# A change to a kernel

A Trainium2 kernel in raw Bass. Each change is traced through the code before it is run; then its result is given, and at the end why.

## The inputs

From the reference program:

~~~python
kernel_name = 'mk_decoder_postln_d1_seqx_r4_4fc5f6'
~~~

The reference program's inputs, by name, type and shape:

~~~text
x: float32 [2, 512, 1024]
ctx_4096: float32 [2, 1024, 1024]
L0_attn_wq: float32 [4096, 1024]
L0_attn_wk: float32 [1024, 1024]
L0_attn_wv: float32 [1024, 1024]
L0_attn_wo: float32 [1024, 4096]
L0_xattn_x1_scale: float32 [1]
L0_xattn_x1_zp: float32 [1]
L0_xattn_x2_scale: float32 [1]
L0_xattn_x2_zp: float32 [1]
L0_ffn_w_gate: float32 [2752, 1024]
L0_ffn_w_up: float32 [2752, 1024]
L0_ffn_w_down: float32 [1024, 2752]
~~~

## The kernel

This version passes the check below. Parts that the changes do not touch are left out, as marked.

~~~python
from contextlib import ExitStack
import concourse.bass as bass
from concourse import mybir
F32 = mybir.dt.float32
F32R = mybir.dt.float32r
BF16 = mybir.dt.bfloat16
U32 = mybir.dt.uint32
U8 = mybir.dt.uint8
I32 = mybir.dt.int32
ALU = mybir.AluOpType
ACT = mybir.ActivationFunctionType
AX_X = mybir.AxisListType.X
P = 128
BATCH, SEQ, DM = 2, 512, 1024
TOK = BATCH * SEQ
TILES = TOK // P
TPB = SEQ // P
DC = DM // P
HQ, HKV, HD = 32, 8, 128
GROUP = HQ // HKV
UNITS = GROUP * BATCH
# ... lines 22 to 27 left out
HALF = 512
NH = DM // HALF
SCALE = float(HD) ** -0.5
EPS = 1e-5
# ... lines 32 to 37 stand in the diff
PA11, PS2, PA12, PS3, PS1, PA22, PS4 = range(7)
PRODUCTS = (PA11, PS2, PA12, PS3, PS1, PA22, PS4)
FIRST_ORDER = (PA11, PS1, PA12, PS2, PS3, PA22, PS4)
OPENS = (PA11, PS2, PS1, PA22)
QUADS = (HQ + 2 * HKV) // 2
KH = DC // 2
# ... lines 44 to 48 left out
EARLY_GU, EARLY_D = 2, 8
# ... lines 50 to 56 stand in the diff
    if not isinstance(count, int) or count > 0:
        engine.wait_ge(semaphore, count)
def build(nc, x_rows, x_cols, w_att, ctx_rows, x1_scale, x1_zp, x2_scale, x2_zp, w_gu, w_down, out):
    with ExitStack() as stack:
# ... lines 61 to 63 left out
        def place(name, shape, dtype, offset=None):
            size = 4 if dtype in (F32, F32R, U32) else 2 if dtype == BF16 else 1
# ... lines 66 to 87 left out
        general = place("general", [P, 1], I32)
# ... lines 89 to 191 left out
        y_sign = place("y_sign", [P, NH, HALF], F32, fast(84))
# ... lines 193 to 271 left out
        ctx_loaded = [sem("ctx_loaded0"), sem("ctx_loaded1")]
        ctx_scaled = sem("ctx_scaled")
        ctx_rounded = sem("ctx_rounded")
        ctx_quant = sem("ctx_quant")
# ... lines 276 to 294 left out
        x2_copied = sem("x2_copied")
# ... lines 296 to 367 left out
        k_rows = nc.dram_tensor("k_rows", (HKV, BATCH, P, SEQ), F32).ap()
        v_rows = nc.dram_tensor("v_rows", (HKV, BATCH, P, SEQ), F32).ap()
        q_rows = nc.dram_tensor("q_rows", (HKV, GROUP, BATCH, P, SEQ), F32).ap()
        wo_high = nc.dram_tensor("wo_high", (HKV + 1, GROUP, P, DM), F32).ap()
        wo_low = nc.dram_tensor("wo_low", (HKV + 1, GROUP, P, DM), F32).ap()
# ... lines 373 to 375 left out
            return ap[:, c, :]
# ... lines 377 to 384 stand in the diff
        BLOCKS = (PA11, PA12, PS3, PS2, PS1, PA22, PS4)
# ... lines 386 to 519 left out
        def g_operand(k):
            if k in (G1, G2):
                rows = slice(int(k == G2) * KH, (int(k == G2) + 1) * KH)
# ... lines 523 to 546 left out
        def _(sp):
# ... lines 548 to 588 left out
            def load_out(g, half):
                cols = slice(half * HALF, (half + 1) * HALF)
# ... lines 591 to 633 left out
            def slot(g, j, first, last):
                if not (last and j + 2 >= UNITS):
                    load_query(g, j + 2)
                if first and j < 6:
                    for event in SLOT_PRODUCTS[j]:
                        keep(*late_product(event))
                if j % GROUP == 0 and not (last and j):
                    load_key(g, j // GROUP + 1)
                if j % GROUP == 1 and not (last and j > GROUP):
                    load_value(g, j // GROUP + 1)
                if j == 4:
                    load_out(g, 0)
                if j == 6:
                    load_out(g, 1)
                if first and j in (4, 5):
                    sp.wait_ge(prod_done, last_product((PS1, PA22)[j - 4]))
                    for tile in range((j - 4) * TPB, (j - 3) * TPB):
                        sp.dma_start(resid[:, tile, :], x_rows[tile]).then_inc(x_loaded[j - 4], 16)
# ... lines 652 to 659 stand in the diff
                tiles_slot(g, j, first, last)
# ... lines 661 to 799 left out
        def _(pe):
# ... lines 801 to 907 left out
            def turn_values(g, b):
                pe.wait_ge(v_loaded, g * BATCH * 16 + (b * 16 + 16))
                wait(pe, p_low, g * UNITS + b * GROUP)
                for a in range(TPB):
                    last = pe.transpose(turn_ps[:, a * P:(a + 1) * P], v_raw[:, a * P:(a + 1) * P], ident[:, :])
                last.then_inc(vt_done, 1)
            def out_product(m, into, t, half):
                b, rows = t // TPB, slice(t % TPB * P, (t % TPB + 1) * P)
# ... lines 916 to 938 left out
            def out_tile(t):
                if t == TPB:
                    pe.wait_ge(o_low, HKV * UNITS)
                for half in range(NH):
                    m = OUT_BLOCKS - 2 * (TILES - t) + half
                    pe.wait_ge(y_added, m - 1)
                    out_product(m, y_ps[1 + half], t, half)
# ... lines 946 to 951 stand in the diff
                else:
# ... lines 953 to 957 left out
                if not first or j >= 1:
# ... lines 959 to 966 stand in the diff
                pe.wait_ge(merged, HKV * UNITS)
# ... lines 968 to 974 left out
            def turn_quantised(t):
                pe.wait_ge(x_quant, t + 1)
                if t == 0:
                    pe.wait_ge(p_low, HKV * UNITS)
# ... lines 979 to 982 left out
            def cross(t):
                pe.wait_ge(xq_ready, t + 1)
                if t == 0:
                    pe.wait_ge(o_low, HKV * UNITS)
# ... lines 987 to 1001 left out
            def turn_x2(t, general):
                pe.wait_ge(ln_done[1], t + 1)
                wait(pe, x2_copied, t if general else min(t, TPB))
                if not general:
                    wait(pe, x2_taken, t - TPB)
                if t == 0:
                    pe.wait_ge(sum_ready, BATCH)
                for c in range(DC):
                    last = pe.transpose(bank(2 + c // 4)[:, (c % 4) * P:(c % 4 + 1) * P],
# ... lines 1011 to 1020 stand in the diff
                    cross(i - 3)
# ... lines 1022 to 1041 left out
            with pe.Fori(1, HKV - 1) as g:
                for j in range(UNITS):
                    slot_of(g, j, False, False)
            g = HKV - 1
            for j in range(UNITS):
                slot_of(g, j, False, True)
            out_tile(2)
            turn_probs(g, 7)
            sum_context(0, 0)
# ... lines 1051 to 1062 stand in the diff
                for c in range(KH):
                    pe.matmul(dst, w[:, c * P:(c + 1) * P], chunk(xh, c), start=(start and c == 0), stop=False, skip_group_check=True)
# ... lines 1065 to 1074 left out
            def chunk_products(n, parity, loads, order):
                first = isinstance(n, int) and n == G_FIRST
                for k, m, p in order:
                    if k == G1:
                        pe.wait_ge(gq_loaded[p], loads)
# ... lines 1080 to 1122 left out
            def gate_up(pair, m):
# ... lines 1124 to 1127 left out
                rows = slice(b * SEQ, (b + 1) * SEQ)
# ... lines 1129 to 1138 left out
            def down(part, c, slot, start, stop):
                pe.wait_ge(d_low, c + (part * FC + 1))
                pe.wait_ge(inter_ready, c + (part * FC + 1))
                for t in range(TPB):
                    rows = xt_h[:, slot, t * P:(t + 1) * P]
                    for half in range(NH):
# ... lines 1145 to 1149 left out
                        cols = slice(half * HALF, (half + 1) * HALF)
                        pe.matmul(bank(t * NH + half), rows, w_h[:, slot, cols], start=start, stop=False)
                        last = pe.matmul(bank(t * NH + half), rows, w_l[:, slot, cols], start=False, stop=stop)
                    if stop:
                        last.then_inc(down_done, 1)
                if not stop:
# ... lines 1156 to 1178 stand in the diff
                left_rest(4, gq[1][:, 0, :], 3)
# ... lines 1180 to 1205 left out
                with pe.Fori(1, TILES // 2) as r:
# ... lines 1207 to 1213 stand in the diff
                pe.wait_ge(shift_ready, TILES)
# ... lines 1215 to 1231 left out
        def _(act):
# ... lines 1233 to 1277 left out
            def value_high(g, b):
                act.wait_ge(vt_done, g * BATCH + (b + 1))
                wait(act, pv_done, g * UNITS + (b - 1) * GROUP)
                act.activation(v_h[b][:, :, :], qt(turn_ps), ACT.Copy).then_inc(v_high, 1)
# ... lines 1282 to 1309 left out
            def sums_high_pair(g, j):
                n = g * UNITS + j
                par, b, h = unit(j)
                if h == 0:
                    act.wait_ge(wo_done, g * 16 + (j // GROUP - 1) * 8)
# ... lines 1315 to 1336 left out
            def scale_context(k, odd, loads):
                act.wait_ge(ctx_loaded[odd], loads * 16)
                act.activation(ctx_raw[:, :], ctx_raw[:, :], ACT.Relu,
                               bias=param(Z2), scale=param(R2)).then_inc(ctx_scaled, 1)
            def quantise_context(k, odd):
                act.wait_ge(ctx_rounded, k + 1)
                act.activation(ctx_q[:, k if isinstance(k, int) else bass.ds(k, 1), :], ctx_raw[:, :], ACT.Identity,
                               bias=param(UNROUND)).then_inc(ctx_quant, 1)
            def slot_of(g, j, first, last):
                events = SLOT_PRODUCTS[j] if first and j < 6 else ()
                def late(event):
# ... lines 1348 to 1353 stand in the diff
                    quantise_context(k, odd)
# ... lines 1355 to 1368 left out
                if j % GROUP == 2 and not (last and j > GROUP):
# ... lines 1370 to 1377 stand in the diff
                if not first:
# ... lines 1379 to 1462 left out
            def copy_turned(t):
                act.wait_ge(xq_turned, t + 1)
                wait(act, cross_done, t - 1)
                act.activation(x_qt[:, t % 2], bank(4).bitcast(BF16).rearrange("p (c q) -> p c q", c=DC),
                               ACT.Copy).then_inc(xq_ready, 1)
# ... lines 1468 to 1471 left out
            def columns_high(t):
                act.wait_ge(x2_turned, t + 1)
                if t == 0:
                    act.wait_ge(ctx_quant, BATCH * KC)
                act.activation(xt_h[:, :, t * P:(t + 1) * P], ps[:, 2:4, :].rearrange("p a (c q) -> p (a c) q", q=P),
                               ACT.Copy)
            def columns_whole(t):
                wait(act, x2_low, t)
                act.activation(x2_whole[:, :, :], ps[:, 2:4, :].rearrange("p a (c q) -> p (a c) q", q=P),
                               ACT.Copy).then_inc(x2_copied, 1)
            def left_high(t):
                act.wait_ge(x2_turned, t + 1)
                if t == 0:
                    act.wait_ge(ctx_quant, BATCH * KC)
                act.activation(xb_h[:, :, t * P:(t + 1) * P], ps[:, 2:4, :].rearrange("p a (c q) -> p (a c) q", q=P),
                               ACT.Copy)
            def left_whole(t):
                act.activation(xb_raw[:, :, t * P:(t + 1) * P], ps[:, 2:4, :].rearrange("p a (c q) -> p (a c) q", q=P),
                               ACT.Copy).then_inc(x2_copied, 1)
            def right_high(t):
                act.wait_ge(x2_turned, t + 1)
                cols = slice((t - TPB) * P, (t - TPB + 1) * P)
                act.activation(x22_h[:, :, cols], bank(3).rearrange("p (c q) -> p c q", q=P), ACT.Copy).then_inc(x22_high, 1)
            def mixed_high(t, of, to, n, made):
                cols = slice((t - TPB) * P, (t - TPB + 1) * P)
                act.wait_ge(t_made, (t - TPB) * 4 + made)
                act.activation(t_h[:, to * KH:(to + n) * KH, cols], t_f[:, of * KH:(of + n) * KH, cols], ACT.Copy).then_inc(t_high, 1)
            def keep_early(k, source):
                act.wait_ge(half_done, k + 1)
                if k == 0:
                    act.wait_ge(x_quant, TILES)
# ... lines 1503 to 1529 stand in the diff
                        root(0, i)
                    normed(1, i - 4)
                    return
                if i < TILES + 4:
# ... lines 1534 to 1540 stand in the diff
                mixed_high(t, T3L, T3H, 2, 4)
            def slot(i):
                if 4 <= i < TILES + 4:
# ... lines 1544 to 1568 stand in the diff
                act.activation(u_act[:, e, :], source, ACT.Silu, scale=param(SIZE_G128)).then_inc(u_silu, 1)
# ... lines 1570 to 1584 left out
            def early_units():
# ... lines 1586 to 1597 left out
                unit_store(C1_LEFT, 1, 1, 0)
# ... lines 1599 to 1608 stand in the diff
                act.wait_ge(g_done, g_at(n, G1))
                wait(act, u3_made, g_count(n) - 1)
                act.activation(c_p1[:, :], g_bank(parity, G1), ACT.Copy).then_inc(p1_kept, 1)
# ... lines 1612 to 1617 left out
            def chunk_units(n, parity):
                unit_size(left(n - 1), 1)
                keep_p1(n, parity)
# ... lines 1621 to 1678 left out
            def down_high(part, c, i, slot, fresh):
# ... lines 1680 to 1689 left out
                act.activation(w_h[:, slot, :], w_raw[:, i, :], ACT.Copy).then_inc(d_high, 1)
                if part == 0 and fresh:
                    act.wait_ge(inter_done, 2 * FC)
                act.activation(xt_h[:, slot, 0:SEQ], inter_g[:, c, part * SEQ:(part + 1) * SEQ], ACT.Identity,
# ... lines 1694 to 1699 left out
            def general_root(n):
                act.wait_ge(g_var, n + 1)
# ... lines 1702 to 1708 stand in the diff
                left_silu(G_FIRST, 0)
# ... lines 1710 to 1716 left out
                for t in range(TILES):
# ... lines 1718 to 1723 left out
                    if t > 0:
# ... lines 1725 to 1731 stand in the diff
                    for i in range(2):
# ... lines 1733 to 1757 left out
        def _(pool):
# ... lines 1759 to 1847 left out
            with pool.Fori(1, HKV - 1) as g:
                for j in range(UNITS):
                    slot_of(g, j, False, False)
            for j in range(UNITS):
                slot_of(HKV - 1, j, False, True)
            def quantise_rows(t):
                pool.wait_ge(x_rounded, t + 1)
                wait(pool, xq_turned, t - 1)
                pool.tensor_scalar(x_q[:, t % 2, :], x_scaled[:, t % 2, :], 1.0, -(ROUND + CENTRE), ALU.mult,
                                   ALU.add).then_inc(x_quant, 1)
            def mixed_low(t, of, to, n, high, made):
                cols = slice((t - TPB) * P, (t - TPB + 1) * P)
                pool.wait_ge(t_high, (t - TPB) * 3 + high)
                pool.wait_ge(t_made, (t - TPB) * 4 + made)
# ... lines 1862 to 1881 stand in the diff
                    t = i - 2
                    pool.wait_ge(x_scaled_done, t + 1)
                    pool.wait_ge(sum_ready, t // TPB + 1)
                    pool.tensor_tensor(resid[:, t, :], resid[:, t, :], ctx_sum[:, t // TPB, :], ALU.add).then_inc(x1_columns, 1)
                if 3 <= i < TILES + 3:
                    t = i - 3
                    pool.wait_ge(shift_ready, t + 1)
                    pool.wait_ge(x1_columns, t + 1)
                    pool.tensor_scalar(resid[:, t, :], resid[:, t, :], 1.0, shift[:, t % 2, :], ALU.mult,
                                       ALU.add).then_inc(x1_moved, 1)
            mask_probs(HKV - 1, 7)
            for i in range(2, FIRST_SLOT + 1):
                quantise_rows(i - 2)
                slot(i, False)
            def rest_of_slots(end, general):
                for i in range(FIRST_SLOT + 1, end):
                    if i < TILES + 2:
                        quantise_rows(i - 2)
                    slot(i, general)
# ... lines 1901 to 1904 left out
            def third_sum(n, parity, loads):
                pool.wait_ge(gq_loaded[parity], loads)
                if not isinstance(n, int) or n > G_FIRST + 1:
                    pool.wait_ge(g_done, g_at(n - 2, G7))
                pool.tensor_tensor(sum_of(parity, S3_SLOT), weight_quarter(parity, 0, 0), weight_quarter(parity, 1, 0),
                                   ALU.subtract).then_inc(ws_made, 1)
            def second_sum(n, parity):
# ... lines 1912 to 1914 left out
                pool.tensor_tensor(sum_of(parity, S2_SLOT), weight_quarter(parity, 1, 1), plain(sum_of(parity, S3_SLOT)),
                                   ALU.subtract).then_inc(ws_made, 1)
            def first_sum(n, parity):
                if not isinstance(n, int) or n > G_FIRST:
                    pool.wait_ge(g_done, g_at(n - 1, G5))
                pool.tensor_tensor(sum_of(parity, S1_SLOT), weight_quarter(parity, 1, 0), weight_quarter(parity, 1, 1),
                                   ALU.add).then_inc(ws_made, 1)
            def fourth_sum(n, parity):
# ... lines 1923 to 1925 left out
                pool.tensor_tensor(sum_of(parity, S4_SLOT), weight_quarter(parity, 0, 1), plain(sum_of(parity, S2_SLOT)),
                                   ALU.subtract).then_inc(ws_made, 1)
            def sums_between(n, parity, loads):
# ... lines 1929 to 1931 left out
                if loads is not None:
                    pool.wait_ge(u_signed, left(n - 1) + 1)
                    third_sum(n + 1, 1 - parity, loads)
                    pool.wait_ge(u_product, right(n - 1) + 1)
                    second_sum(n + 1, 1 - parity)
            def gate_up_low(slot, i, f):
                pool.wait_ge(f_high, f + 1)
                pool.tensor_tensor(w_l[:, slot, :], w_raw[:, i, :], w_h[:, slot, :].bitcast(F32),
                                   ALU.subtract).then_inc(f_low, 1)
            def down_low(part, c, i, slot):
                pool.wait_ge(d_high, c + (part * FC + 1))
                pool.tensor_tensor(w_l[:, slot, :], w_raw[:, i, :], w_h[:, slot, :].bitcast(F32),
# ... lines 1944 to 1950 stand in the diff
                second_sum(2, 0)
# ... lines 1952 to 1956 left out
                with pool.Fori(2, G_LAST // 2) as r:
                    for odd in range(2):
# ... lines 1959 to 1965 stand in the diff
                        gate_up_low(f, f % 2, pair * 4 + f)
# ... lines 1967 to 1976 left out
        def _(dve):
            def x_sums(i, c):
                if i == PS1:
                    dve.tensor_tensor(chunk(xf_l[PS1], c), x_raw(X12, c), x_raw(X11, c), ALU.subtract).then_inc(x_sum, 1)
                    return
                if i == PS3:
                    dve.wait_ge(x_low, x_count(X12, c))
                    dve.tensor_tensor(x_raw(X12, c), x_raw(X22, c), x_raw(X12, c), ALU.subtract).then_inc(x_sum, 1)
                if i == PS2:
                    dve.wait_ge(x_sum, KH + 3 * c + 1)
                    dve.tensor_tensor(chunk(xf_l[PS2], c), chunk(xf_l[PS3], c), x_raw(X11, c), ALU.add).then_inc(x_sum, 1)
                if i == PA22:
                    dve.wait_ge(x_sum, KH + 3 * c + 2)
                    dve.tensor_tensor(chunk(xf_l[PA22], c), x_raw(X21, c), chunk(xf_l[PS2], c), ALU.subtract).then_inc(x_sum, 1)
            def x_rest(block, c):
                h, l = x_operand(block)
                dve.wait_ge(x_high, x_count(block, c))
                dve.tensor_tensor(chunk(l, c), x_raw(block, c), plain(chunk(h, c)), ALU.subtract).then_inc(x_low, 1)
            def x_sum_rest(i, c):
                dve.wait_ge(x_high, operand_count(i, c))
                dve.tensor_tensor(chunk(xo_l[i], c), chunk(xf_l[i], c), plain(chunk(xo_h[i], c)), ALU.subtract).then_inc(x_low, 1)
# ... lines 1998 to 2055 left out
            def value_low(g, b):
                dve.wait_ge(v_high, g * BATCH + (b + 1))
                dve.tensor_tensor(v_l[b][:, :, :], qt(turn_ps), plain(v_h[b][:, :, :]), ALU.subtract).then_inc(v_low, 1)
# ... lines 2059 to 2085 left out
            def sums_low_pair(g, j):
                n = g * UNITS + j
                par, b, h = unit(j)
                for i in range(2):
                    rows = slice(i * 2 * P, (i + 1) * 2 * P)
# ... lines 2091 to 2093 left out
            def add_product(m, source, t, half):
                cols = slice(half * HALF, (half + 1) * HALF)
# ... lines 2096 to 2104 left out
            def add_half(t, half):
                add_product(OUT_BLOCKS - 2 * (TILES - t) + half, y_ps[1 + half], t, half)
            def find_sizes():
                dve.memset(misfits[:, :], 0.0).then_inc(size_step, 1)
                dve.wait_ge(sample_loaded, 48)
                dve.scalar_tensor_tensor(out=sample[:, :, :], in0=sample[:, :, :], scalar=-1.0, in1=sample[:, :, :],
                                         op0=ALU.mult, op1=ALU.max).then_inc(size_step, 1)
# ... lines 2112 to 2116 left out
                dve.tensor_scalar(param(SIZE_D128), param(SIZE_D), 128.0, None, ALU.mult).then_inc(sizes_ready, 1)
            def add_misfits(n, s):
                dve.wait_ge(fu_checked, n + 1)
                wait(dve, fu_added, n)
                dve.tensor_tensor(misfits[:, 0:1], misfits[:, 0:1], misfits[:, 1 + s % 2:2 + s % 2], ALU.add).then_inc(fu_added, 1)
            def check_tile(g, s):
# ... lines 2123 to 2128 left out
                dve.scalar_tensor_tensor(out=raw, in0=unit, scalar=param(SIZE_G + size_of(s)), in1=raw, op0=ALU.mult,
                                         op1=ALU.not_equal, accum_out=misfits[:, 1 + s % 2:2 + s % 2]).then_inc(fu_checked, 1)
            def round_context(k, odd):
                dve.wait_ge(ctx_scaled, k + 1)
                dve.tensor_scalar(ctx_raw[:, :], ctx_raw[:, :], QMAX, ROUND, ALU.min,
                                  ALU.add).then_inc(ctx_rounded, 1)
            def slot_of(g, j, first, last):
                events = SLOT_PRODUCTS[j] if first and j < 6 else ()
                def late(event):
# ... lines 2138 to 2143 stand in the diff
                    add_slot(g, j, 0, last)
# ... lines 2145 to 2153 left out
                if not first or j >= 1:
# ... lines 2155 to 2162 stand in the diff
                    round_context(k, odd)
# ... lines 2164 to 2250 left out
            def ln_half(k, t, half):
                if 0 <= t < TILES:
                    if half == 0:
                        wait(dve, ln_done[k], t - 1)
                    cols = slice(half * HALF, (half + 1) * HALF)
# ... lines 2256 to 2282 left out
            def round_rows(t):
                dve.wait_ge(x_scaled_done, t + 1)
                dve.tensor_scalar(x_scaled[:, t % 2, :], x_scaled[:, t % 2, :], QMAX, ROUND, ALU.min,
                                  ALU.add).then_inc(x_rounded, 1)
            def cross_add(t):
                dve.wait_ge(cross_done, t + 1)
                dve.wait_ge(x1_moved, t + 1)
                dve.scalar_tensor_tensor(out=resid[:, t, :], in0=ps[:, 0:2, :].rearrange("p a n -> p (a n)"),
                                         scalar=param(S12), in1=resid[:, t, :], op0=ALU.mult,
                                         op1=ALU.add).then_inc(cross_added, 1)
                dve.wait_ge(cross_added, t + 1)
            def choose_path():
                dve.wait_ge(misfit_sum, 1)
                dve.tensor_scalar(general[:, :], bank(0)[:, 0:1], 1.0, None, ALU.min).then_inc(path_chosen, 1)
            def columns_low(t):
                dve.wait_ge(x2_copied, t + 1)
                rows = slice(t * P, (t + 1) * P)
                dve.tensor_tensor(xt_l[:, :, rows], x2_whole[:, :, :], xt_h[:, :, rows].bitcast(F32),
                                  ALU.subtract).then_inc(x2_low, 1)
            def mix_columns(t):
                s = t - TPB
                cols = slice(s * P, (s + 1) * P)
                raw1, raw2 = xb_raw[:, 0:KH, cols], xb_raw[:, KH:DC, cols]
                mixed = [t_part(t_f, k)[:, :, cols] for k in (T1L, T2L, T3L, T4L)]
                x12, x22 = (bank(k).rearrange("p (c q) -> p c q", q=P) for k in (2, 3))
                dve.wait_ge(x2_turned, t + 1)
                dve.wait_ge(x2_low, s + 1)
                dve.tensor_tensor(mixed[0], x12, raw1, ALU.subtract).then_inc(t_made, 1)
                dve.wait_ge(t_made, s * 4 + 1)
                dve.wait_ge(x22_high, s + 1)
                dve.tensor_tensor(mixed[1], x22, mixed[0], ALU.subtract).then_inc(t_made, 1)
                dve.wait_ge(t_made, s * 4 + 2)
                dve.tensor_tensor(mixed[2], mixed[1], raw1, ALU.subtract).then_inc(t_made, 1)
                dve.tensor_tensor(mixed[3], raw2, mixed[1], ALU.subtract).then_inc(t_made, 1)
                dve.tensor_tensor(x22_l[:, :, cols], x22, plain(x22_h[:, :, cols]), ALU.subtract).then_inc(x2_taken, 1)
                if t == TILES - 1:
                    dve.wait_ge(t_high, TPB * 3)
# ... lines 2320 to 2326 stand in the diff
                ln_link(0, i - 1, 0)
                ln_half(1, i - 4, 0)
                ln_link(0, i - 1, 1)
# ... lines 2330 to 2341 stand in the diff
                if i < TILES:
                    dve.wait_ge(y_added, TILE_ADDED[i])
                ln_half(0, i, 0)
                ln_link(1, i - 4, 1)
                ln_half(0, i, 1)
                ln_link(1, i - 4, 2)
                ln_variance(0, i)
                ln_link(1, i - 4, 3)
# ... lines 2350 to 2372 stand in the diff
            def rounded_up(dst, rounded, sizes):
                return dve.scalar_tensor_tensor(out=dst, in0=rounded, scalar=ROUND, in1=sizes, op0=ALU.subtract, op1=ALU.is_gt)
            def integer_part(dst, rounded, up):
                return dve.scalar_tensor_tensor(out=dst, in0=rounded, scalar=ROUND, in1=up, op0=ALU.subtract, op1=ALU.subtract)
            def with_sign(dst, sizes, signed):
                return dve.scalar_tensor_tensor(out=dst.bitcast(U32), in0=signed.bitcast(U32), scalar=0x80000000,
                                                in1=sizes.bitcast(U32), op0=ALU.bitwise_and, op1=ALU.bitwise_or)
            def unit_product(u, e, up):
                dve.wait_ge(u_silu, u + 1)
                dve.scalar_tensor_tensor(out=u_val[:, e, :], in0=up, scalar=param(SIZE_U), in1=u_act[:, e, :],
                                         op0=ALU.mult, op1=ALU.mult).then_inc(u_product, 1)
            def joined_product(u, e, source):
                dve.wait_ge(u_silu, u + 1)
                dve.wait_ge(u_signed, u - 1)
                dve.scalar_tensor_tensor(out=u_val[P - REST:P, e, :], in0=source[REST:P, :],
                                         scalar=param(SIZE_U)[REST:P, :], in1=u_act[P - REST:P, e, :],
                                         op0=ALU.mult, op1=ALU.mult).then_inc(u_product, 1)
            def unit_truncate(u, e):
                sizes = u_size[:, e, :]
                def then(k, instruction):
                    instruction.then_inc(u_step, 1)
                    dve.wait_ge(u_step, u * U_STEPS + k)
                dve.wait_ge(u_sized, u + 1)
                halves = sizes.bitcast(U32)
                then(1, dve.tensor_scalar(sizes, sizes, 0.25, HALVES - 0.25, ALU.max, ALU.add))
                then(2, dve.tensor_scalar(halves, halves, 1, 1, ALU.logical_shift_right, ALU.logical_shift_left))
                dve.scalar_tensor_tensor(out=sizes, in0=sizes, scalar=HALVES, in1=u_act[:, e, :], op0=ALU.subtract,
                                         op1=ALU.mult).then_inc(u_signed, 1)
            def early_add(k, source):
                whole = {0: 6, 1: 7, 2: 8, 3: 9, 4: 10}[k]
                dst = early[:, k, :] if k < 4 else c_j[:, :]
                dve.wait_ge(whole_done, whole)
                dve.wait_ge(early_kept, k + 1)
                dve.tensor_tensor(dst, bank(source), dst, ALU.add).then_inc(early_added, 1)
            def early_units():
# ... lines 2408 to 2421 left out
                unit_product(C0_RIGHT, 1, early[:, 1, :])
# ... lines 2423 to 2428 stand in the diff
                dve.wait_ge(g_done, g_at(n, G6))
                dve.wait_ge(p1_kept, g_count(n))
                wait(dve, u_silu, right(n) - 3)
                dve.tensor_tensor(c_u2[:, parity, :], g_bank(parity, G6), c_p1[:, :], ALU.add).then_inc(u2_made, 1)
            def third_sum2(n, parity):
                dve.wait_ge(g_done, g_at(n, G7))
                dve.tensor_tensor(c_u3[:, :], g_bank(parity, G7), c_p1[:, :], ALU.add).then_inc(u3_made, 1)
            def right_up(n, parity, dst):
                dve.wait_ge(g_done, g_at(n, G5))
                dve.wait_ge(u3_made, g_count(n))
                dve.tensor_tensor(dst[:, :], g_bank(parity, G5), c_u3[:, :], ALU.add).then_inc(up_right, 1)
            def left_up(n, parity, dst):
                dve.wait_ge(g_done, g_at(n, G4))
                dve.wait_ge(u3_made, g_count(n))
                dve.tensor_tensor(dst[:, :], g_bank(parity, G4), c_u3[:, :], ALU.add).then_inc(up_left, 1)
            def right_gate(n, parity):
                dve.wait_ge(g_done, g_at(n, G3))
                dve.wait_ge(u2_made, g_count(n))
                dve.tensor_tensor(c_u2[:, parity, :], g_bank(parity, G3), c_u2[:, parity, :], ALU.add).then_inc(gate_right, 1)
            def chunk_units(n, parity):
# ... lines 2449 to 2451 left out
                second_sum2(n, parity)
# ... lines 2453 to 2459 left out
            def last_units():
                n = G_LAST
# ... lines 2462 to 2469 stand in the diff
                unit_product(UNIT_20_LEFT, 0, c_p1[:, :])
# ... lines 2471 to 2484 left out
            def unit_finish(t, half):
                n = t * NH + half
                cols = slice(half * HALF, (half + 1) * HALF)
                sizes, rounded, whole = y_size[:, half, :], y_round[:, half, :], y_int[:, half, :]
                def then(k, instruction):
                    instruction.then_inc(y_step, 1)
                    if half == 0:
# ... lines 2492 to 2501 stand in the diff
                if half == 0:
# ... lines 2503 to 2505 left out
            def truncate(pair, m):
                n = pair * 4 + m
                dve.wait_ge(silu_done, n + 1)
                dve.tensor_tensor(act_v[:, m % 2, :], silu[:, m % 2, :], bank(2 * m + 1), ALU.mult).then_inc(v_done, 1)
                dve.wait_ge(v_done, n + 1)
                def then(k, instruction):
                    instruction.then_inc(trunc_step, 1)
                    dve.wait_ge(trunc_step, n * TRUNC_STEPS + k)
                then(1, size(act_a[:, :], act_v[:, m % 2, :]))
# ... lines 2515 to 2526 left out
            def finish(n, t):
                def then(k, instruction):
                    instruction.then_inc(trunc_step, 1)
                    dve.wait_ge(trunc_step, 2 * FC * TRUNC_STEPS + n * (DN_STEPS + G_STEPS) + k)
# ... lines 2531 to 2548 left out
                dve.tensor_scalar(var, small[:, 13:14], EPS, None, ALU.add).then_inc(g_var, 1)
                dve.wait_ge(g_root, n + 1)
                after(3, dve.reciprocal(r0, root))
                after(4, dve.scalar_tensor_tensor(out=sq, in0=r0, scalar=r0, in1=var, op0=ALU.mult, op1=ALU.mult))
                after(5, dve.tensor_scalar(corr, sq, -0.5, 1.5, ALU.mult, ALU.add))
                after(6, dve.tensor_tensor(inv, r0, corr, ALU.mult))
# ... lines 2555 to 2564 stand in the diff
                chunk_units(3, 1)
# ... lines 2566 to 2578 left out
                dve.wait_ge(ln_scale[2], TILES)
# ... lines 2580 to 2586 stand in the diff
                with dve.Fori(1, FC // 2) as pair:
# ... lines 2588 to 2631 left out
~~~

## The check

Each version is built for the chip and then run in the instruction-level simulator with its race detector on. The run must end, and the outputs must be finite and agree with the reference within bounds. A version can fail by a data race, a semaphore race, a deadlock, NaN or inf, wrong values, a read of memory that it has not written, or a refusal by the build. The simulator fills memory that was never written with NaN and refuses most reads of bytes that still belong to an earlier tile. The race detector takes semaphore waits and drains, with what follows from them, as order. Queue order serves between TensorE's matmuls and transposes, except in the row-tile case below; on another engine it does not order a compute instruction's write after an earlier compute instruction's read, whatever the distance. It also counts as data races, when nothing orders them, two engines on one PSUM bank and 32-partition quadrant, reads included; two matmuls from different row tiles of one tiling mode into one bank and quadrant; and two Pool instructions in which different Q7 cores both read or both write the same 16 partitions, the cores being counted from each operand's start partition. A wait on an engine's compute instruction covers its earlier compute instructions. Most reads of SBUF or PSUM bytes last written under another tensor's name are refused, padding included.

## Change 1, to the kernel above

~~~diff
--- before.py
+++ after.py
@@ -32,6 +32,7 @@
 MASKED = -3.0e38
 ROUND = 12582912.0
 HALVES = 4194304.0
+WIDE_HALVES = 6291456.0
 QMAX = 255.0
 LOW_BY_POOL = 6
 CENTRE = 128.0
@@ -50,7 +51,7 @@
 EARLY = EARLY_GU + EARLY_D
 U_TILES = 3 * FC
 D_NEAR = 6
-FIRST_SLOT = 5
+FIRST_SLOT = 6
 G1, G2, G3, G4, G5, G6, G7 = range(7)
 G_FIRST, G_LAST = 2, FC - 2
 def wait(engine, semaphore, count):
@@ -377,8 +378,8 @@
         def contexts(g, j, first, last):
             if not first and not last and j in (1, 3):
                 return [(g * 2 + (j // 2 - 2), j // 2, g)]
-            if last and 1 <= j <= 4:
-                k = 2 * (HKV - 2) + j - 1
+            if last and j % 2 == 1:
+                k = 2 * (HKV - 2) + j // 2
                 return [(k, k % 2, k // 2 + 1)]
             return []
         X11, X12, X21, X22 = range(4)
@@ -652,8 +653,8 @@
                 if first and j == 7:
                     for i, source in ((S1, x1_scale), (Z1, x1_zp), (S2, x2_scale), (Z2, x2_zp)):
                         sp.dma_start(param(i), source.rearrange("(a b) -> a b", a=1).to_broadcast([P, 1])).then_inc(prm_loaded, 16)
-                if last and j in (0, 2, 3, 4):
-                    k = 2 * (HKV - 2) + max(j - 1, 0)
+                if last and j % 2 == 0:
+                    k = 2 * (HKV - 2) + j // 2
                     load_context(k, k % 2)
                 if not first and not last and j in (0, 2):
                     load_context(g * 2 + (j // 2 - 2), j // 2)
@@ -946,6 +947,8 @@
             def slot_of(g, j, first, last):
                 early = first and j < 6
                 scores(g, j)
+                if j % GROUP == 1:
+                    turn_values(g, j // GROUP)
                 if early:
                     for event in SLOT_PRODUCTS[j]:
                         product(*late_product(event))
@@ -959,8 +962,6 @@
                     turn_probs(g, j - 1)
                 if not early:
                     out_slot(g, j, 1, last)
-                if j % GROUP == 0:
-                    turn_values(g, j // GROUP)
             def sum_context(b, half):
                 pe.wait_ge(ctx_quant, (b + 1) * KC)
                 pe.wait_ge(cur_copied, HKV * UNITS)
@@ -1011,10 +1012,10 @@
                                         resid[:, t, c * P:(c + 1) * P], ident[:, :])
                 last.then_inc(x2_turned, 1)
             def slot(i, general=False):
-                if i + 2 < TILES:
-                    out_tile(i + 2)
-                if 5 <= i < TILES + 5:
-                    turn_x2(i - 5, general)
+                if 3 <= i < TILES - 1:
+                    out_tile(i + 1)
+                if 6 <= i < TILES + 6:
+                    turn_x2(i - 6, general)
                 if 2 <= i < TILES + 2:
                     turn_quantised(i - 2)
                 if 3 <= i < TILES + 3:
@@ -1051,12 +1052,13 @@
             sum_context(0, 1)
             out_tile(3)
             values_pair(g, 6)
+            slot(2)
             sum_context(1, 0)
             sum_context(1, 1)
             pe.wait_ge(misfit_row, 1)
             pe.wait_ge(y_added, OUT_BLOCKS - 12)
             pe.matmul(bank(0)[:, 0:1], ones_bf[:, :], misfit[:, :], start=True, stop=True).then_inc(misfit_sum, 1)
-            for i in range(2, FIRST_SLOT):
+            for i in range(3, FIRST_SLOT):
                 slot(i)
             def half_product(dst, w, operand, start):
                 xh, xl = operand
@@ -1156,23 +1158,23 @@
                     last.then_inc(d_used, 1)
             path = choose(pe)
             with pe.If(path == 0):
-                for i in range(FIRST_SLOT, TILES + 2):
+                for i in range(FIRST_SLOT, TILES + 3):
                     slot(i)
                 pe.wait_ge(y_added, OUT_BLOCKS)
                 pe.wait_ge(x2_low, TPB)
                 pe.wait_ge(gq_loaded[0], 32)
                 first_half(6, gq[0][:, 0, :])
                 first_half(7, gq[0][:, 1, :])
-                slot(TILES + 2)
+                slot(TILES + 3)
                 left_rest(6, gq[0][:, 0, :], 1)
                 left_rest(7, gq[0][:, 1, :], 2)
-                slot(TILES + 3)
+                slot(TILES + 4)
                 pe.wait_ge(xq_ready, TILES)
                 pe.wait_ge(shift_ready, TILES)
                 pe.wait_ge(gq_loaded[1], 32)
                 first_half(4, gq[1][:, 0, :])
                 first_half(5, gq[1][:, 1, :])
-                slot(TILES + 4)
+                slot(TILES + 5)
                 pe.wait_ge(cross_added, TILES)
                 pe.wait_ge(jw_loaded, 16)
                 first_half(0, jw)
@@ -1207,7 +1209,7 @@
                     for k in range(2):
                         down_tile(r * 2 + k, k, False)
             with pe.Else():
-                for i in range(FIRST_SLOT, TILES + 5):
+                for i in range(FIRST_SLOT, TILES + 6):
                     slot(i, True)
                 pe.wait_ge(y_added, OUT_BLOCKS)
                 pe.wait_ge(xq_ready, TILES)
@@ -1348,6 +1350,8 @@
                     n, i = late_product(event)
                     behind(n, i, n + 1, (n + 1) // 2, (n + 1) % 2, n + 1 < QUADS)
                 copy_current(g, j)
+                if j % GROUP == 1:
+                    value_high(g, j // GROUP)
                 if not (last and j == UNITS - 1):
                     query_high(g, j + 1)
                 for k, odd, loads in contexts(g, j - 1, first, last):
@@ -1370,8 +1374,6 @@
                     if first and j == 2:
                         act.wait_ge(w_low, block_count(QUADS - 2, PS4))
                     key_high(g, j // GROUP + 1)
-                if j % GROUP == 0:
-                    value_high(g, j // GROUP)
                 for k, odd, loads in contexts(g, j, first, last):
                     act.wait_ge(prm_ready, 1)
                     scale_context(k, odd, loads)
@@ -1503,27 +1505,33 @@
                 dst = early[:, k, :] if k < 4 else c_j[:, :]
                 act.activation(dst, bank(source), ACT.Copy).then_inc(early_kept, 1)
             def fast_slot(i):
-                t = i - 5
+                t = i - 6
+                without_out = i >= TILES - 1
+                if i == TILES + 3:
+                    keep_early(0, 6)
+                    keep_early(1, 7)
+                if i == TILES + 5:
+                    keep_early(2, 4)
+                    keep_early(3, 5)
+                if without_out:
+                    if t < TPB:
+                        left_high(t)
+                    else:
+                        right_high(t)
+                    if i < TILES + 2:
+                        copy_turned(i - 2)
                 if i < TILES + 4:
                     root(1, i - 4)
                 if i < TILES + 1:
                     normed(0, i - 1)
-                if t < TPB:
+                if not without_out:
                     left_high(t)
-                else:
-                    right_high(t)
                 if i < TILES + 3:
                     row_shift(i - 3)
                 if i < TILES + 1:
                     scale_rows(i - 1)
-                if i < TILES + 2:
+                if not without_out:
                     copy_turned(i - 2)
-                if i == TILES + 2:
-                    keep_early(0, 6)
-                    keep_early(1, 7)
-                if i == TILES + 4:
-                    keep_early(2, 4)
-                    keep_early(3, 5)
                 if t < TPB:
                     left_whole(t)
                     if i < TILES:
@@ -1534,7 +1542,7 @@
                     normed(1, i - 4)
                 mixed_high(t, T1L, T1H, 1, 1)
                 mixed_high(t, T2L, T2H, 1, 2)
-                if i == TILES + 4:
+                if i == TILES + 5:
                     act.wait_ge(xq_turned, TILES)
                     keep_early(4, 0)
                     act.activation(ln[:, 0, 21:22], ln[:, 0, 20:21], ACT.Silu)
@@ -1544,25 +1552,28 @@
                     root(1, i - 4)
                 if 1 <= i < TILES + 1:
                     normed(0, i - 1)
-                if 5 <= i < TILES + 5:
-                    columns_high(i - 5)
+                if 6 <= i < TILES + 6:
+                    columns_high(i - 6)
                 if 3 <= i < TILES + 3:
                     row_shift(i - 3)
                 if 1 <= i < TILES + 1:
                     scale_rows(i - 1)
                 if 2 <= i < TILES + 2:
                     copy_turned(i - 2)
-                if 5 <= i < TILES + 5:
-                    columns_whole(i - 5)
+                if 6 <= i < TILES + 6:
+                    columns_whole(i - 6)
                 if i < TILES:
                     root(0, i)
                 if 4 <= i < TILES + 4:
                     normed(1, i - 4)
             g = HKV - 1
+            for k, odd, loads in contexts(g, UNITS - 1, False, True):
+                quantise_context(k, odd)
+            slot(0)
             probs_high(g, 7)
-            slot(0)
+            slot(1)
             sums_high_pair(g, 6)
-            for i in range(1, FIRST_SLOT):
+            for i in range(2, FIRST_SLOT):
                 slot(i)
             def unit_silu(u, e, source):
                 wait(act, u_signed, u - 1)
@@ -1599,10 +1610,10 @@
                 act.wait_ge(early_added, 1)
                 unit_silu(C0_RIGHT, 1, early[:, 0, :])
                 unit_size(C0_RIGHT, 1)
+                keep_p1(G_FIRST, 0)
                 unit_store(J_LEFT, 0, FC - 1, 0)
                 act.wait_ge(early_added, 3)
                 unit_silu(C1_RIGHT, 0, early[:, 2, :])
-                keep_p1(G_FIRST, 0)
                 unit_size(C1_RIGHT, 0)
                 unit_store(C0_RIGHT, 1, 0, 1)
             def keep_p1(n, parity):
@@ -1702,7 +1713,7 @@
                 act.activation(ln[:, 0, 15:16], ln[:, 0, 14:15], ACT.Sqrt).then_inc(g_root, 1)
             path = choose(act)
             with act.If(path == 0):
-                for i in range(FIRST_SLOT, TILES + 5):
+                for i in range(FIRST_SLOT, TILES + 6):
                     fast_slot(i)
                 early_units()
                 unit_store(C1_RIGHT, 0, 1, 1)
@@ -1725,7 +1736,7 @@
                         normed(2, t - 1)
                 root(2, TILES - 1)
             with act.Else():
-                for i in range(FIRST_SLOT, TILES + 5):
+                for i in range(FIRST_SLOT, TILES + 6):
                     slot(i)
                 act.wait_ge(wo_done, OUT_BLOCKS)
                 for c in range(2):
@@ -1862,20 +1873,20 @@
                 pool.tensor_tensor(t_l[:, of * KH:(of + n) * KH, cols], t_f[:, of * KH:(of + n) * KH, cols],
                                    plain(t_h[:, to * KH:(to + n) * KH, cols]), ALU.subtract).then_inc(t_low, 1)
             def slot(i, general):
-                if not general and 6 <= i < TPB + 6:
-                    cols = slice((i - 6) * P, (i - 5) * P)
-                    pool.wait_ge(x2_copied, i - 5)
+                if not general and 7 <= i < TPB + 7:
+                    cols = slice((i - 7) * P, (i - 6) * P)
+                    pool.wait_ge(x2_copied, i - 6)
                     pool.tensor_tensor(xb_l[:, :, cols], xb_raw[:, :, cols], plain(xb_h[:, :, cols]),
                                        ALU.subtract).then_inc(x2_low, 1)
-                if not general and TPB + 6 <= i < TILES + 6:
-                    t = i - 6
+                if not general and TPB + 7 <= i < TILES + 7:
+                    t = i - 7
                     mixed_low(t, T1L, T1H, 1, 1, 2)
                     mixed_low(t, T2L, T2H, 1, 2, 4)
                     if t < TILES - 1:
                         mixed_low(t, T3L, T3H, 2, 3, 4)
-                if general and 6 <= i < LOW_BY_POOL + 6:
-                    rows = slice((i - 6) * P, (i - 5) * P)
-                    pool.wait_ge(x2_copied, i - 5)
+                if general and 7 <= i < LOW_BY_POOL + 7:
+                    rows = slice((i - 7) * P, (i - 6) * P)
+                    pool.wait_ge(x2_copied, i - 6)
                     pool.tensor_tensor(xt_l[:, :, rows], x2_whole[:, :, :], xt_h[:, :, rows].bitcast(F32),
                                        ALU.subtract).then_inc(x2_low, 1)
                 if 2 <= i < TILES + 2:
@@ -1944,7 +1955,7 @@
                                    ALU.subtract).then_inc(d_low, 1)
             path = choose(pool)
             with pool.If(path == 0):
-                rest_of_slots(TILES + 6, False)
+                rest_of_slots(TILES + 7, False)
                 pool.wait_ge(x2_kept, 16 * TILES)
                 pool.wait_ge(x2_turned, TILES)
                 third_sum(2, 0, 64)
@@ -1959,7 +1970,7 @@
                         sums_between(r * 2 + odd, odd, r * 32 + (32 + 32 * odd))
                 sums_between(G_LAST, 0, None)
             with pool.Else():
-                rest_of_slots(max(LOW_BY_POOL + 6, TILES + 3), True)
+                rest_of_slots(max(LOW_BY_POOL + 7, TILES + 3), True)
                 pool.wait_ge(cross_done, TILES)
                 with pool.Fori(0, PAIRS) as pair:
                     for f in range(4):
@@ -2138,6 +2149,8 @@
                     n, i = late_product(event)
                     behind(n, i, n + 1, (n + 1) // 2, (n + 1) % 2, n + 1 < QUADS)
                 softmax_bias(g, j)
+                if j % GROUP == 1:
+                    value_low(g, j // GROUP)
                 for event in events[:1]:
                     late(event)
                 if not events:
@@ -2155,8 +2168,6 @@
                     probs_low(g, j - 1)
                 if not events:
                     add_slot(g, j, 1, last)
-                if j % GROUP == 0:
-                    value_low(g, j // GROUP)
                 if not first and j == UNITS - 1:
                     check_tile(g, EARLY + j)
                 for k, odd, loads in contexts(g, j, first, last):
@@ -2320,7 +2331,7 @@
                     dve.tensor_tensor(t_l[:, T3L * KH:(T3L + 2) * KH, cols], t_f[:, T3L * KH:(T3L + 2) * KH, cols],
                                       plain(t_h[:, T3H * KH:(T3H + 2) * KH, cols]), ALU.subtract).then_inc(x2_taken, 1)
             def slot(i, general=False):
-                if i == 2:
+                if i == 3:
                     choose_path()
                 if 4 <= i < TILES + 4:
                     cross_add(i - 4)
@@ -2330,12 +2341,12 @@
                 ln_half(1, i - 4, 1)
                 ln_link(0, i - 1, 2)
                 ln_variance(1, i - 4)
-                if i == 2:
+                if i == 3:
                     context_sums(1)
                 ln_link(0, i - 1, 3)
                 for half in range(NH):
-                    if 2 <= i < TILES - 2:
-                        add_half(i + 2, half)
+                    if 3 <= i < TILES - 1:
+                        add_half(i + 1, half)
                     if half == 0:
                         ln_link(0, i - 1, 4)
                 ln_link(1, i - 4, 0)
@@ -2350,23 +2361,24 @@
                 ln_link(1, i - 4, 4)
                 if 1 <= i < TILES + 1:
                     round_rows(i - 1)
-                if general and LOW_BY_POOL + 5 <= i < TILES + 5:
-                    columns_low(i - 5)
-                if not general and TPB + 5 <= i < TILES + 5:
-                    mix_columns(i - 5)
+                if general and LOW_BY_POOL + 6 <= i < TILES + 6:
+                    columns_low(i - 6)
+                if not general and TPB + 6 <= i < TILES + 6:
+                    mix_columns(i - 6)
             dve.wait_ge(fu_checked, U_TILES)
             dve.wait_ge(fu_added, U_TILES - 1)
             dve.tensor_reduce(misfit[:, :], misfits[:, :], AX_X, ALU.max).then_inc(misfit_row, 1)
             g = HKV - 1
+            slot(0)
             for half in range(NH):
                 add_half(2, half)
             probs_low(g, 7)
+            slot(1)
             context_sums(0)
-            slot(0)
             for half in range(NH):
                 add_half(3, half)
             sums_low_pair(g, 6)
-            for i in range(1, FIRST_SLOT):
+            for i in range(2, FIRST_SLOT):
                 slot(i)
             def size(dst, value):
                 return dve.scalar_tensor_tensor(out=dst, in0=value, scalar=-1.0, in1=value, op0=ALU.mult, op1=ALU.max)
@@ -2423,6 +2435,7 @@
                 early_add(2, 2)
                 early_add(3, 3)
                 unit_truncate(C0_RIGHT, 1)
+                second_sum2(G_FIRST, 0)
                 dve.wait_ge(early_added, 4)
                 unit_product(C1_RIGHT, 0, early[:, 3, :])
             def second_sum2(n, parity):
@@ -2462,8 +2475,8 @@
                 left_up(n - 1, 1, c_u3)
                 dve.wait_ge(up_left, g_count(n) - 1)
                 unit_product(left(n - 1), 1, c_u3[:, :])
+                second_sum2(n, 0)
                 unit_truncate(left(n - 1), 1)
-                second_sum2(n, 0)
                 third_sum2(n, 0)
                 left_up(n, 0, c_p1)
                 dve.wait_ge(up_left, g_count(n))
@@ -2492,10 +2505,12 @@
                         ln_link(2, t - 1, k - 1)
                     dve.wait_ge(y_step, n * Y_STEPS + k)
                 dve.wait_ge(y_read, n + 1)
-                then(1, dve.tensor_scalar(rounded, sizes, 128.0, ROUND, ALU.min, ALU.add))
-                then(2, rounded_up(whole, rounded, sizes))
-                then(3, integer_part(whole, rounded, whole))
-                then(4, dve.tensor_tensor(whole, whole, y_sign[:, half, :], ALU.mult))
+                halves = rounded.bitcast(U32)
+                then(1, dve.tensor_scalar(rounded, sizes, 128.0, -0.25, ALU.min, ALU.add))
+                then(2, dve.tensor_scalar(rounded, rounded, WIDE_HALVES, None, ALU.add))
+                then(3, dve.tensor_scalar(halves, halves, 1, 1, ALU.logical_shift_right, ALU.logical_shift_left))
+                then(4, dve.scalar_tensor_tensor(out=whole, in0=rounded, scalar=WIDE_HALVES, in1=y_sign[:, half, :],
+                                                 op0=ALU.subtract, op1=ALU.mult))
                 dve.wait_ge(x2_back[t // TPB], 16 * TPB)
                 dve.scalar_tensor_tensor(out=rows2[:, t, cols], in0=whole, scalar=127.0, in1=rows2[:, t, cols],
                                          op0=ALU.min, op1=ALU.add).then_inc(y_added2, 1)
@@ -2555,10 +2570,9 @@
                 dve.tensor_scalar(x, x, mean, inv, ALU.subtract, ALU.mult).then_inc(rows_done, 1)
             path = choose(dve)
             with dve.If(path == 0):
-                for i in range(FIRST_SLOT, TILES + 5):
+                for i in range(FIRST_SLOT, TILES + 6):
                     slot(i)
                 early_units()
-                second_sum2(G_FIRST, 0)
                 unit_truncate(C1_RIGHT, 0)
                 third_sum2(G_FIRST, 0)
                 right_up(G_FIRST, 0, c_low)
@@ -2580,7 +2594,7 @@
                 dve.tensor_scalar(rows2[:, t, :], rows2[:, t, :], ln_of(2, t)[:, 19:20], ln_of(2, t)[:, 20:21], ALU.mult,
                                   ALU.add).then_inc(ln_done[2], 1)
             with dve.Else():
-                for i in range(FIRST_SLOT, TILES + 5):
+                for i in range(FIRST_SLOT, TILES + 6):
                     slot(i, True)
                 for m in range(4):
                     truncate(0, m)
~~~

### Trace

1. Hunks in order.
- WIDE_HALVES is added and FIRST_SLOT goes 5→6.
- `contexts` in the last group moves to j=1,3,5,7; `load_context` moves to j=0,2,4,6 (ctx_raw, ctx_quant).
- PE, ACT and DVE value turning moves from slot 4b's end into slot 4b+1 (turn_ps, v_h, v_l).
- PE `slot`: `out_tile(i+1)` for i=3..6, `turn_x2(i-6)`; slot(2) now precedes `sum_context(1, ·)` and the misfit matmul on bank 0.
- Fast and general loops end one slot later.
- ACT `fast_slot` is reordered; the last quantise is added; slots 0 and 1 move up; `keep_p1` moves up.
- Pool shifts by one slot.
- DVE: `choose_path` and `context_sums(1)` go from slot 2 to slot 3, `add_half(i+1)`, slots 0 and 1 earlier, `second_sum2` earlier, new `unit_finish` arithmetic.

2. Contexts. The last group gives k=12,13,14,15 at j=1,3,5,7. ACT's slot call `contexts(g, j - 1, ...)` quantises 12,13,14 at j=2,4,6, and the added `contexts(g, UNITS - 1, False, True)` quantises 15. SP loads the same k at j=0,2,4,6. DVE rounds k=15 in slot 7. ctx_quant reaches 16 before `sum_context(1, ·)` needs it. Counts agree.

3. Value turning. Does turn_ps change its order of users? Old PE order: turn_probs(4b-1) in slot 4b, turn_values(b), then turn_probs(4b) in slot 4b+1. New: turn_values(b) follows scores(4b+1) and still precedes turn_probs(4b). `wait(pe, p_low, g * UNITS + b * GROUP)` covers units below 4b, whose probs_low(4b-1) sits in DVE slot 4b. ACT's value_high and DVE's value_low both come early in slot 4b+1, before that slot's probabilities. SP's load_value in slot 1 follows that slot's kept products, which PE issues after turn_values. No cycle shows in these lines.

4. New arithmetic. For size s, s-0.25 plus 6291456 lies in a binade with spacing 0.5. For s in [n, n+1) the sum rounds to n or n+0.5; the tie at s=n goes to the even pattern, the integer n. Shifting right and left by one clears the half bit. At s=0, 6291455.75 ties to 6291456, giving 0. At 128 the result is 128, which the later `min` at 127 handles. The Trainium skill says shifts are raw and exact in bit mode. Four `then` steps remain, so y_step counts do not move. Each step waits for the previous one. This closes by values.

5. Tail order. DVE slot(0) waits for tile 0's adds. Tiles 0 and 1 have m=OUT_BLOCKS-16..OUT_BLOCKS-13, below add_half(2)'s m=OUT_BLOCKS-12, so they are earlier on DVE. ACT slot(0) `root(0,0)` waits for DVE slot(0), which needs nothing from ACT. probs_high(7) then feeds probs_low(7), and slot(1) gives x_scaled and x_rounded. Pool quantises row 0, PE slot(2) turns it behind p_low≥64. No deadlock. Whether x_scaled's bytes alias attention operands is in omitted placements.

6. Bank 0 is the next place. PE writes it with `pe.matmul(bank(0)[:, 0:1], ones_bf..., misfit...)`. DVE reads it in `choose_path`: `dve.tensor_scalar(general[:, :], bank(0)[:, 0:1], 1.0, ...)`. PE's cross(0), in slot 3, writes what `cross_add` reads as `ps[:, 0:2, :]`, so bank 0 again. What keeps cross(0) behind the misfit read?

7. Old chain. DVE slot(2) ran choose_path, then add_half(4,0). PE slot(3) began with out_tile(5): m=OUT_BLOCKS-6, `pe.wait_ge(y_added, m - 1)` = OUT_BLOCKS-7. Tile 4 half 0 has index OUT_BLOCKS-8, so that add makes the count OUT_BLOCKS-7. The wait therefore covered choose_path, and cross(0) in the same PE slot followed it.

8. New chain. choose_path is the first DVE work of slot 3. PE slot(3) runs out_tile(4), turn_quantised(1), cross(0). out_tile(4) waits y_added≥OUT_BLOCKS-9 and then OUT_BLOCKS-8. The latter is tile 3 half 1, added before DVE slot(2). Neither covers slot 3.

9. Other waits before cross(0). turn_quantised(1) waits x_quant≥2: Pool's quantise_rows(1), from x_rounded≥2, from round_rows(1), the end of DVE slot(2). cross(0) waits xq_ready≥1: ACT copy_turned(0) in slot 2, which depends on xq_turned and on DVE slot 2 at most. o_low≥64 comes from DVE's sums_low_pair(g, 6), before slot(2). `sum_ready`≥BATCH is waited on only by turn_x2(0) in slot 6. `choose(pe)` comes after slot 5. So no printed wait orders the DVE read before the PE overwrite. The rest of cross is omitted, and an explicit path_chosen wait there would close this; the old program did not require one.

10. Consequence: by the printed waits alone, a TensorE write and a VectorE read on one bank and quadrant are unordered. The Trainium skill's PSUM page says such a pair must be semaphore-guarded by bank and quadrant. In simulated time the read may well come first, but the detector counts order only.

11. Fast path. Slots 6..13 run on PE, ACT and DVE, Pool to 14. cross ends at i=10, turn_x2(7) at 13. PE does first_half(6),(7) before slot(11), and ACT's keep_early(0),(1) open slot 11. first_half(4),(5) precede slot(13), matching keep_early(2),(3). At i=7, left_high(1) is behind PE turn_x2(1), which needs left_whole(0) from ACT slot 6. At i=10, right_high(4) follows turn_x2(4) with x2_copied≥4. copy_turned(i-2) needs rows scaled in earlier slots. Pool's x2_low matches x2_copied with i-6. These match.

12. Early units. keep_p1 now waits for G1 of chunk 2 before the J_LEFT store; second_sum2 waits p1_kept. ACT reaches unit_silu(C1_RIGHT) without needing DVE's C1 product. Nothing printed shows a cycle.

13. Ranking. The lost y_added link between choose_path and cross(0) on bank 0 is the one fault found. It would show as an unordered PSUM access in slot 3, before the branch. The forecast is a data race, tempered by the unseen remainder of cross.

Verdict before the run: it fails with a data race (chance of passing: 36 in 100).

### Result

The version failed with a data race.

~~~text
RaceCondition: Single-core race (core 0)
WRITE(ctx_raw_157) without proper synchronization with prior op READ(ctx_raw_157) which is Activation instruction #839, but this WRITE is only synchronized with Activation instructions through #838. The current op is SDMA packets on HWDGE queue of SP (qSPDynamicHW) engines 0,1,2,3,4,5,6,7,8,9,10,11,12,13,14,15 (#518 on engine 0).
Prior Instruction I-7387 : ACT Activation wait:S[ctx_rounded]>=12 out=[dt.bfloat16@ctx_q_156_set+11264:[[16384, 128], [1, 1024]]] in=[dt.float32@ctx_raw_157_set:[[1024, 128], [1, 1024]], dt.float32@prm_55_set+20:[[24, 128], [1, 1]], 1, 0] func=ActivationFunctionType.Identity  update:S[ctx_quant]++1
Current Instruction I-1030 :  SP DMACopy wait:S[ctx_quant]>=12 out=[dt.float32@ctx_raw_157_set:[[1024, 128], [1, 1024]]] in=[dt.float32@ctx_rows_set+1572864:[[1024, 128], [1, 1024]]] queue=qSPDynamicHW mode=Copy oob_is_err=True cce_op=AluOpType.bypass single_packet=False ant_dge_precooked=True  update:S[ctx_loaded0]+=16
~~~

## Trying a fix

The message sets SP's load of context 12 (row offset 1572864 = 12*131072, wait `ctx_quant>=12`) against ACT #839, a read for context 11 (output offset 11264 = 11*1024). ACT's slot 0 of the last group calls `contexts(g, j - 1, ...)` with -1. Python gives -1 % 2 == 1 and -1 // 2 == -1, so the changed test `last and j % 2 == 1` yields k = 14 - 2 - 1 = 11 again. The first quantisation already raised the count to 12; #839 is uncounted by SP's wait and makes later counts one too high. The old `1 <= j` excluded this. The guard belongs in `contexts`, covering all callers. No other printed call passes a negative slot. Separately, trace steps 6 to 10 leave `cross(0)` unordered after `choose_path`; a `path_chosen` wait mends that.

~~~diff
--- before.py
+++ after.py
@@ -379,5 +379,5 @@
             if not first and not last and j in (1, 3):
                 return [(g * 2 + (j // 2 - 2), j // 2, g)]
-            if last and j % 2 == 1:
+            if last and j > 0 and j % 2 == 1:
                 k = 2 * (HKV - 2) + j // 2
                 return [(k, k % 2, k // 2 + 1)]
@@ -1020,4 +1020,6 @@
                     turn_quantised(i - 2)
                 if 3 <= i < TILES + 3:
+                    if i == 3:
+                        pe.wait_ge(path_chosen, 1)
                     cross(i - 3)
             plain_product(0, X11, 0, PA11, True, False)
~~~

With the guard, contexts 12 to 15 are each quantised once, so `ctx_quant` ends at 16 and each reload waits for the last read. The added TensorE wait needs `choose_path`, whose `misfit_sum` is issued earlier and whose preceding DVE slots need nothing from TensorE's slot 3, so no cycle shows. The remaining risk is the tail: slots 0 and 1 run earlier, and the placements that might alias attention operands are left out. Chance of passing: 66 in 100.

The patched version passed the check.

The run confirms the guard and shows no deadlock from the added wait; the patched version was not run on a chip. The guard cures the fault and gives up nothing of the change. The `path_chosen` wait was not tested alone: "leave `cross(0)` unordered" guesses at the left-out rest of `cross`, so the wait may be more order than needed.

## Why change 1 failed

The rule is that a write must be ordered after an earlier read, and a wait orders only what its count covers. The old `1 <= j <= 4` protected these lines by shutting out -1.

A chip would be exposed too: the Trainium skill's architecture page calls unsynchronised access to the same memory a real hazard. The duplicate could put the newly loaded values in `ctx_q`'s slot 11. The effect on a chip is not run.

The trace in hindsight. The trace forecast a data race, but by another cause: it blamed bank 0 between `choose_path` and `cross(0)`, while the message names `ctx_raw`.

Step 2 is false: "quantises 12,13,14 at j=2,4,6" leaves out the call at j=0. "Counts agree" is false as well: `ctx_quant` ends at 17 and reaches 16 at k=14.

Step 13's "the one fault found" missed the fault that the run met. Steps 9 and 10 rested on left-out lines of `cross`. Step 9's "waited on only by turn_x2(0)" holds for TensorE's printed waits alone: Pool's slot 6 also waits for that count of `sum_ready`, which does not order `cross(0)`. No message names bank 0, and the patched version carries a wait there, so its pass does not show that the unguarded pair was a fault. That pass agrees, on the branch that the run took, with what the trace said of `turn_ps`, the new rounding and the shifted loops.

To carry over. When a range test on a slot index becomes a parity test, evaluate it at every index its callers pass, `j - 1` at j = 0 included: in Python -1 % 2 is 1, and one extra call both adds an access and puts the semaphore count ahead.
